# A change to a kernel

A Trainium2 kernel in raw Bass. Each change is traced through the code before it is run; then its result is given, and at the end why.

## The inputs

From the reference program:

~~~python
kernel_name = 'mk_conv_preact_d2_conv_nchw128_1a9ae1'
~~~

The reference program's inputs, by name, type and shape:

~~~text
x: float32 [16, 128, 64, 64]
L0_conv_g_pos: float32 [3, 128, 128, 3, 3]
L0_conv_g_neg: float32 [3, 128, 128, 3, 3]
L0_conv_bias: float32 [128]
L0_conv_input_factor: float32 []
L0_conv_output_factor: float32 []
L1_conv_Wq: float32 [64, 128]
L1_conv_Wk: float32 [64, 128]
L1_conv_Wv: float32 [64, 128]
L1_conv_B: float32 [64, 64]
L1_conv_Wm: float32 [128, 64]
~~~

## The kernel

This version passes the check below. Parts that the changes do not touch are left out, as marked.

~~~python
from contextlib import ExitStack
import concourse.bass as bass
from concourse import mybir
ALU = mybir.AluOpType
ACT = mybir.ActivationFunctionType
F32 = mybir.dt.float32
F16 = mybir.dt.float16
P = 128
B, H, W = 16, 64, 64
NP = 3
IC = 64
GROUP = 4
EPS = 1e-5
ROWS = 16
NG = H // ROWS
PX = ROWS * W
HALF = PX // 2
TP = ROWS // 2
PW = W + 2
STEPS = NG * NP
# ... lines 21 to 23 left out
ALPHA = 0.1 * C * C
KAPPA = 1023.0 / (LEVELS + ALPHA * LEVELS ** 3)
WSCALE = 64.0
STEP = 2.0 ** -8
ADC = C * 0.01 / STEP / (KAPPA * WSCALE)
CLIP = 16.0 / STEP
ROUND = 1.5 * 2.0 ** 23
ADC_SCALE = (2 * ADC, ADC, ADC)
ADC_ROUND = (2 * ROUND, ROUND, -ROUND)
ADC_CLIP = (2 * CLIP, CLIP, CLIP)
def conv_layers_kernel(nc, x, g_pos, g_neg, bias, in_factor, out_factor, Wq, Wk, Wv, Bm, Wm, out):
# ... lines 35 to 39 left out
    with ctx:
        def sb(name, shape, dt=F32):
            return ctx.enter_context(nc.sbuf_tensor(name, shape, dt))
        def sem(name):
            return ctx.enter_context(nc.semaphore(name))
        xs = [sb(f"xs{i}", [P, H * W]) for i in range(2)]
        x1 = sb("x1", [P, 2, H * W])
        fh = sb("fh", [P, H + 2, PW], F16)
        fl = sb("fl", [P, H + 2, PW], F16)
# ... lines 49 to 51 left out
        WH = sb("WH", [P, NP, 3, 4, P], F16)
        WL = sb("WL", [P, NP, 3, 4, P], F16)
        lv = [sb(f"lv{i}", [P, PX]) for i in range(2)]
# ... lines 55 to 71 left out
        zh = work("zh", F16, PX)
        zl = work("zl", F16, PX)
        ek = work("ek", F32, HALF)
# ... lines 75 to 86 left out
        rs = two("rs", [P, 1])
        sc1 = sb("sc1", [P, 1])
        bi1 = sb("bi1", [P, 1])
        bi2 = sb("bi2", [P, 1])
        wqkv = [sb(f"wqkv{i}", [P, 3 * IC], F16) for i in range(2)]
        eb2 = sb("eb2", [P, P])
        wmh = sb("wmh", [P, P], F16)
        wml = [sb(f"wml{i}", [P, P], F16) for i in range(2)]
# ... lines 95 to 100 stand in the diff
        outf = sb("outf", [P, 1])
        fin = sb("fin", [P, 1])
        CK = P * 9
        gp = x1[:, 0, 0:NP * CK]
# ... lines 105 to 113 stand in the diff
        loaded = [sem(f"loaded{g}") for g in range(NG)]
# ... lines 115 to 123 stand in the diff
        w_done = sem("w_done")
        zeroed = sem("zeroed")
        b_exp = sem("b_exp")
        small_turned = sem("small_turned")
        small_high = sem("small_high")
        small_done = sem("small_done")
        mid_ready = sem("mid_ready")
        m2_copied = sem("m2_copied")
# ... lines 132 to 137 stand in the diff
        biased = sem("biased")
        first_done = sem("first_done")
# ... lines 140 to 147 left out
        th_ready = sem("th_ready")
        tl_ready = sem("tl_ready")
        stats_in = [sem("stats_in0"), sem("stats_in1")]
# ... lines 151 to 155 left out
        gvar = [sem("gvar0"), sem("gvar1")]
        pool_step = [sem("pool_step0"), sem("pool_step1")]
        scale_made = sem("scale_made")
        scale_ready = sem("scale_ready")
        z_scale = sem("z_scale")
# ... lines 161 to 166 stand in the diff
        nd_ready = sem("nd_ready")
        rec_ready = sem("rec_ready")
# ... lines 169 to 175 left out
        def waits_apart(eng, *waits):
            values = [v if isinstance(v, int) else eng.to_reg(v) for _, v in waits]
# ... lines 178 to 183 stand in the diff
            eng.tensor_tensor(t[:, 0, rows, :], d[0], d[2], ALU.subtract)
# ... lines 185 to 203 stand in the diff
                cols = slice(g * PX, (g + 1) * PX)
                sp.dma_start(xs[parity][:, cols].rearrange("p (a n) -> p a n", a=1),
                             x_v[:, bass.ds(image, 1), cols]).then_inc(loaded[g], 16)
            def store(image, parity, k):
                sp.wait_ge(second_done, nth(image, NG, k))
                cols = slice(k * PX, (k + 1) * PX)
# ... lines 210 to 221 stand in the diff
            sp.dma_start(wqk_in[0:IC, :], Wq).then_inc(small_loaded, 16)
            sp.dma_start(wqk_in[IC:P, :], Wk).then_inc(small_loaded, 16)
            sp.dma_start(wv_in[0:IC, :], Wv).then_inc(small_loaded, 16)
            sp.wait_ge(zeroed, 1)
            sp.dma_start(bm_in[0:IC, 0:IC], Bm).then_inc(small_loaded, 16)
            sp.dma_start(bm_in[IC:P, IC:P], Bm).then_inc(small_loaded, 16)
            sp.dma_start(wm_in[:, 0:IC], Wm).then_inc(small_loaded, 16)
# ... lines 229 to 237 stand in the diff
                    load(p + 1, 1 - parity, NG - 1)
                for g in range(NG):
                    if nxt and g < NG - 1 and not (isinstance(p, int) and p + 2 >= B):
                        sp.wait_ge(first_done, nth(p, NG, g))
                        load(p + 2, parity, g)
                    if prev:
                        store(p - 1, 1 - parity, g)
            phases(sp, phase)
            for k in range(NG):
# ... lines 247 to 269 stand in the diff
                    wh, wl = WH[:, plane, y, j, :], WL[:, plane, y, j, :]
                    th, tl = TH[parity][:, j, rows, y:y + W], TL[parity][:, j, rows, y:y + W]
                    nc.tensor.matmul(out, wh, th, start=fresh and y == 0, stop=False,
                                     skip_group_check=True)
                    nc.tensor.matmul(out, wh, tl, start=False, stop=False, skip_group_check=True)
# ... lines 275 to 294 stand in the diff
                                 start=True, stop=True).then_inc(grouped[which], 1)
            def project(bank, cols, w):
                high, low = (t[:, cols * IC:(cols + 1) * IC] for t in wqkv)
                for m, (lhsT, rhs) in enumerate(((high, zh[w]), (low, zh[w]), (high, zl[w]))):
                    for h in range(2):
                        last = nc.tensor.matmul(bank[h * IC:(h + 1) * IC, :], lhsT,
                                                rhs[:, h * HALF:(h + 1) * HALF], start=m == 0,
                                                stop=m == 2, skip_group_check=True)
# ... lines 303 to 309 stand in the diff
                    pe.wait_ge(gvar[0], nth(image, 1, 0, -2))
                if w:
                    pe.wait_ge(rounded, STEPS * B)
                project(banks[w][0], 1, w)
                project(banks[w][1], 2, w).then_inc(kv_ready, 1)
            def numerator_denominator(image, k, w):
                pe.wait_ge(exp_ready, nth(image, NG, k))
                nc.tensor.matmul(banks[w][0], eb2[:, :], ek[w], start=True, stop=True)
                pe.wait_ge(ekv_ready, nth(image, NG, k))
                nc.tensor.matmul(banks[w][1], eb2[:, :], ekv[w], start=True, stop=True).then_inc(nd_ready, 1)
            def queries(image, k, w):
                pe.wait_ge(rec_ready, nth(image, NG, k))
                project(banks[w][0], 0, w).then_inc(q_ready, 1)
            def mix(image, k, w):
                pe.wait_ge(o_low, nth(image, NG, k))
                for h, src in ((0, sa[w]), (1, sbb[w])):
                    out = banks[w][1 - h]
# ... lines 327 to 373 stand in the diff
                b = q % 2
                if not (isinstance(image, int) and image == 0 and q < 2):
                    act.wait_ge(fl_ready, nth(image, NG, q - 2))
                    act.wait_ge(fh_ready, nth(image, NG, q - 2))
                nc.scalar.activation(lv[b][:, :], xs[parity][:, q * PX:(q + 1) * PX], ACT.Identity,
                                     bias=bi1[:, :], scale=sc1[:, :]).then_inc(leveled, 1)
            def cubic(image, q):
                b = q % 2
                act.wait_ge(quantised, nth(image, NG, q))
                nc.scalar.activation(lv[b][:, :], nn[:, :], ACT.Square).then_inc(squared, 1)
                act.wait_ge(squared, nth(image, NG, q))
                nc.scalar.activation(lv[b][:, :], lv[b][:, :], ACT.Identity, bias=KAPPA,
                                     scale=KAPPA * ALPHA).then_inc(cubed, 1)
# ... lines 387 to 391 left out
            def adc_round(p, n, first_image):
# ... lines 393 to 396 left out
                nc.scalar.activation(u[i][:, :, :].rearrange("p (t e) w -> p e t w", e=2),
                                     pairs[n % 3][:, :, :].rearrange("p e (t w) -> p e t w", w=W),
                                     ACT.Identity, bias=ADC_ROUND[i],
                                     scale=ADC_SCALE[i]).then_inc(rounded, 1)
# ... lines 401 to 403 left out
            def z_high(image, parity, k, w):
# ... lines 405 to 408 left out
                nc.scalar.activation(zh[w], x1[:, parity, k * PX:(k + 1) * PX], ACT.Identity,
                                     bias=bi2[:, :], scale=rs[1][:, :]).then_inc(zh_ready, 1)
            def exponent(image, k, w):
                act.wait_ge(kv_ready, nth(image, NG, k))
                nc.scalar.activation(ek[w], banks[w][0], ACT.Exp, scale=1.0 / WSCALE).then_inc(exp_ready, 1)
            def gated_high(image, k, w):
# ... lines 415 to 427 stand in the diff
                        add_bias(p, parity, n // NP)
                    if prev and cur and n in (3, 5, 7, 9):
                        z_high(p - 1, 1 - parity, (n - 3) // 2, 0)
                    if nxt and n >= 4 and n % 2 == 0:
                        level(p + 1, 1 - parity, (n - 4) // 2)
# ... lines 433 to 436 left out
                    if nxt and n >= 5 and n % 2 == 1:
                        cubic(p + 1, (n - 5) // 2)
                if not cur and prev:
                    for k in range(NG):
                        z_high(p - 1, 1 - parity, k, k)
                    for stage in (exponent, gated_high):
# ... lines 443 to 489 stand in the diff
                    c = 2 * g + h
                    last = nc.vector.bn_stats(st[:, c, :], src[:, c * HALF:(c + 1) * HALF])
                last.then_inc(stats_in[which], 1)
                if g == NG - 1:
                    waits_apart(dve, (stats_in[which], nth(image, NG, NG - 1)))
                    nc.vector.bn_aggr(mv[which][:, :], st[:, :, :].rearrange("p a b -> p (a b)")
                                      ).then_inc(aggregated[which], 1)
            def group_moments(which, image):
                dve.wait_ge(grouped[which], nth(image, 1, 0))
                nc.vector.bn_stats(gst[which][:, :], L[which][:, 0:GROUP]).then_inc(gstats[which], 1)
                waits_apart(dve, (gstats[which], nth(image, 1, 0)))
                nc.vector.bn_aggr(gmv[which][:, :], gst[which][:, :]).then_inc(gmean[which], 1)
                dve.wait_ge(gmean[which], nth(image, 1, 0))
                nc.vector.tensor_scalar(gv[which][:, :], L[which][:, GROUP:GROUP + 1], 1.0 / GROUP, gmv[which][:, 1:2],
                                        ALU.mult, ALU.add).then_inc(gvar[which], 1)
            def stats_x(image, parity, g):
                dve.wait_ge(loaded[g], nth(image, 16, 15))
                channel_stats(0, xs[parity], image, g)
            def quantise(image, q):
                b = q % 2
                dve.wait_ge(leveled, nth(image, NG, q))
                nc.vector.tensor_scalar(lv[b][:, :], lv[b][:, :], ROUND, ROUND - LEVELS, ALU.add, ALU.max
                                        ).then_inc(clip_lo, 1)
                dve.wait_ge(clip_lo, nth(image, NG, q))
                nc.vector.tensor_scalar(nn[:, :], lv[b][:, :], ROUND + LEVELS, ROUND, ALU.min, ALU.subtract
                                        ).then_inc(quantised, 1)
            def split_f(image, q):
# ... lines 517 to 523 left out
                rows = slice(1 + q * ROWS, 1 + (q + 1) * ROWS)
                nc.vector.tensor_scalar(fh[:, rows, 1:1 + W], lv[b][:, :].rearrange("p (r w) -> p r w", w=W),
                                        ROUND, ROUND, ALU.add, ALU.subtract).then_inc(fh_ready, 1)
            def rows_high(image, parity, g):
                dve.wait_ge(fh_ready, nth(image, NG, min(g + 1, NG - 1)))
                if not (isinstance(image, int) and image < 2):
                    dve.wait_ge(conv_ready, nth(image, STEPS, STEPS - 1, 2))
                winograd_rows(nc.vector, fh, TH[parity], g).then_inc(th_ready, 1)
            def mix_middle(p, n):
                pair, m = pairs[n % 3], m2
                dve.wait_ge(m2_copied, nth(p, STEPS, n))
# ... lines 535 to 548 stand in the diff
                                               op0=ALU.subtract, op1=ALU.add).then_inc(combined, 1)
                dve.wait_ge(combined, nth(p, NG, g))
                dve.wait_ge(biased, nth(p, NG, g))
                if g == 0 and not (isinstance(p, int) and p < 2):
# ... lines 553 to 564 left out
            def ratio(image, k, w):
                dve.wait_ge(nd_ready, nth(image, NG, k))
                nc.vector.reciprocal(rec[w], banks[w][0]).then_inc(rec_ready, 1)
                dve.wait_ge(rec_ready, nth(image, NG, k))
                nc.vector.tensor_tensor(rec[w], banks[w][1], rec[w], ALU.mult).then_inc(ratio_ready, 1)
# ... lines 570 to 579 left out
            def second_residual(image, parity, k, w):
                dve.wait_ge(mix_ready, nth(image, NG, k))
                for h in range(2):
                    xh = x1[:, parity, (2 * k + h) * HALF:(2 * k + h + 1) * HALF]
# ... lines 584 to 614 stand in the diff
                    if cur and n in (2, 3):
                        rows_high(p, parity, n)
                    if nxt and n in (5, 7, 9, 11):
                        quantise(p + 1, (n - 5) // 2)
                    if nxt and n in (6, 8, 10):
# ... lines 620 to 628 stand in the diff
                        ratio(p - 1, k, k)
                    for k in range(NG):
                        gate(p - 1, k, k)
                    for k in range(NG):
# ... lines 633 to 662 stand in the diff
                nc.gpsimd.tensor_copy(gin[which][:, GROUP:GROUP + 1], mv[which][:, 1:2]).then_inc(spread[which], 1)
            def inverse_std(which, image):
                s = pool_step[which]
                waits_apart(pool, (gvar[which], nth(image, 1, 0)))
                nc.gpsimd.tensor_scalar(rs[which][:, :], gv[which][:, :], EPS, None, ALU.add).then_inc(s, 1)
                pool.wait_ge(s, nth(image, 2, 0))
                nc.gpsimd.tensor_tensor(rs[which][:, :], rs[which][:, :], mhalf[:, :], ALU.pow).then_inc(s, 1)
            def scale_x(image):
# ... lines 671 to 678 left out
            def scale_z(image):
                inverse_std(1, image)
                waits_apart(pool, (pool_step[1], nth(image, 2, 1)))
                nc.gpsimd.tensor_scalar(bi2[:, :], gmv[1][:, 0:1], rs[1][:, :], -1.0, ALU.mult, ALU.mult
                                        ).then_inc(z_scale, 1)
# ... lines 684 to 696 stand in the diff
                                            ).then_inc(zl_ready, 1)
            def low_part(image, q):
                pool.wait_ge(fh_ready, nth(image, NG, q))
                rows = slice(1 + q * ROWS, 1 + (q + 1) * ROWS)
                if q == 0 and not (isinstance(image, int) and image == 0):
                    pool.wait_ge(tl_ready, nth(image, NG, NG - 1, 1))
                nc.gpsimd.tensor_tensor(fl[:, rows, 1:1 + W], lv[q % 2][:, :].rearrange("p (r w) -> p r w", w=W),
                                        fh[:, rows, 1:1 + W], ALU.subtract).then_inc(fl_ready, 1)
            def rows_low(image, parity, g):
                pool.wait_ge(fl_ready, nth(image, NG, min(g + 1, NG - 1)))
# ... lines 707 to 744 stand in the diff
_OUT = ((B, P, H, W), "float32")
# ... lines 746 to 761 left out
~~~

## The check

Each version is built for the chip and then run in the instruction-level simulator with its race detector on. The run must end, and the outputs must be finite and agree with the reference within bounds. A version can fail by a data race, a semaphore race, a deadlock, NaN or inf, wrong values, a read of memory that it has not written, or a refusal by the build. The simulator fills memory that was never written with NaN and refuses most reads of bytes that still belong to an earlier tile.

## Change 1, to the kernel above

~~~diff
--- before.py
+++ after.py
@@ -95,6 +95,7 @@
         ident = sb("ident", [P, P])
         gsum = sb("gsum", [P, P])
         mask = sb("mask", [P, GROUP])
+        mask_made = sem("mask_made")
         mhalf = sb("mhalf", [P, 1])
         bcol = sb("bcol", [P, 1])
         inf = sb("inf", [P, 1])
@@ -105,9 +106,8 @@
         gn = x1[:, 1, 0:NP * CK]
         ws = T[1][:, :, :, :, :].rearrange("p a b c d -> p (a b c d)")[:, 0:2 * 9 * 2 * P].bitcast(F32)
         ws = ws.rearrange("p (i y j c) -> p i y j c", i=NP, y=3, j=2)
-        wqk_in, wv_in, bm_in, wm_in = (u[0][:, :, :].rearrange("p r w -> p (r w)")[:, n * P:(n + 1) * P]
-                                       for n in range(4))
-        esum = lv[0][:, 0:3 * P].rearrange("p (y c) -> p y c", y=3)
+        wqk_in, wv_in, bm_in, wm_in = (x1[:, 1, NP * CK + n * P:NP * CK + (n + 1) * P] for n in range(4))
+        esum = ek[0][:, 0:3 * P].rearrange("p (y c) -> p y c", y=3)
         pairs = [ctx.enter_context(nc.psum_tensor(f"pair{i}", [P, 2, HALF], F32)) for i in range(3)]
         L = [ctx.enter_context(nc.psum_tensor(f"L{i}", [P, HALF], F32)) for i in range(2)]
         banks = [[t[:, :] for t in L]] + [[t[:, 0, :], t[:, 1, :]] for t in pairs]
@@ -115,9 +115,11 @@
         stored = [sem(f"stored{g}") for g in range(NG)]
         g_loaded = [sem(f"g_loaded{i}") for i in range(NP)]
         small_loaded = sem("small_loaded")
+        factors_loaded = sem("factors_loaded")
         pads_zero = sem("pads_zero")
         consts_made = sem("consts_made")
         const_step = sem("const_step")
+        w_diff = sem("w_diff")
         w_step = sem("w_step")
         w_turned = sem("w_turned")
         w_high = sem("w_high")
@@ -132,6 +134,7 @@
         mid_mixed = sem("mid_mixed")
         conv_ready = sem("conv_ready")
         rounded = sem("rounded")
+        clipped01 = sem("clipped01")
         clipped = sem("clipped")
         summed = sem("summed")
         combined = sem("combined")
@@ -161,6 +164,8 @@
         zf_ready = sem("zf_ready")
         zl_ready = sem("zl_ready")
         zh_ready = sem("zh_ready")
+        last_zf = sem("last_zf")
+        last_zl = sem("last_zl")
         kv_ready = sem("kv_ready")
         exp_ready = sem("exp_ready")
         ekv_ready = sem("ekv_ready")
@@ -178,6 +183,8 @@
             eng.wait_ge(consts_made, 1)
             for (s, _), v in zip(waits, values):
                 eng.wait_ge(s, v)
+        def turn_bank(n):
+            return pairs[n // 2][:, n % 2, :] if n < 6 else L[n % 2][:, :]
         def winograd_rows(eng, f, t, g):
             d = [f[:, g * ROWS + k:g * ROWS + k + ROWS - 1:2, :] for k in range(4)]
             rows = slice(g * TP, (g + 1) * TP)
@@ -185,19 +192,22 @@
             eng.tensor_tensor(t[:, 1, rows, :], d[1], d[2], ALU.add)
             eng.tensor_tensor(t[:, 2, rows, :], d[2], d[1], ALU.subtract)
             return eng.tensor_tensor(t[:, 3, rows, :], d[3], d[1], ALU.subtract)
+        def clip_plane(eng, n):
+            i = n % NP
+            return eng.tensor_scalar(u[i][:, :, :], u[i][:, :, :], ADC_ROUND[i] + ADC_CLIP[i],
+                                     ADC_ROUND[i] - ADC_CLIP[i], ALU.min, ALU.max)
         block = ctx.enter_context(nc.Block())
         def nth(image, per_image, m, back=0):
             return image * per_image + (m + 1 - back * per_image)
         def phases(eng, phase):
-            phase(-1, 1, False, False, True)
-            phase(0, 0, False, True, True)
-            phase(1, 1, True, True, True)
+            phase(0, 0, (False, False, True, True))
+            phase(1, 1, (False, True, True, True))
             with eng.Fori(2, B - 3, 2) as p:
-                phase(p, 0, True, True, True)
-                phase(p + 1, 1, True, True, True)
-            phase(B - 2, 0, True, True, True)
-            phase(B - 1, 1, True, True, False)
-            phase(B, 0, True, False, False)
+                phase(p, 0, (True, True, True, True))
+                phase(p + 1, 1, (True, True, True, True))
+            phase(B - 2, 0, (True, True, True, True))
+            phase(B - 1, 1, (True, True, True, False))
+            phase(B, 0, (True, True, False, False))
         @block.sync
         def _(sp):
             def load(image, parity, g):
@@ -210,12 +220,11 @@
                 sp.dma_start(out_v[:, bass.ds(image, 1), cols],
                              x1[:, parity, cols].rearrange("p (a n) -> p a n", a=1)
                              ).then_inc(stored[k], 16)
-            load(0, 0, 0)
-            for g in range(1, NG):
+            for g in range(NG):
                 load(0, 0, g)
-            sp.dma_start(bcol[:, :], bias.rearrange("(c a) -> c a", a=1)).then_inc(small_loaded, 16)
-            sp.dma_start(inf[:, :], in_factor.partition_broadcast(P)).then_inc(small_loaded, 16)
-            sp.dma_start(outf[:, :], out_factor.partition_broadcast(P)).then_inc(small_loaded, 16)
+            sp.dma_start(inf[:, :], in_factor.partition_broadcast(P)).then_inc(factors_loaded, 16)
+            sp.dma_start(bcol[:, :], bias.rearrange("(c a) -> c a", a=1)).then_inc(factors_loaded, 16)
+            sp.dma_start(outf[:, :], out_factor.partition_broadcast(P)).then_inc(factors_loaded, 16)
             for i in range(NP):
                 sp.dma_start(gp[:, i * CK:(i + 1) * CK], gp_v[:, i, :]).then_inc(g_loaded[i], 16)
                 sp.dma_start(gn[:, i * CK:(i + 1) * CK], gn_v[:, i, :]).then_inc(g_loaded[i], 16)
@@ -229,9 +238,8 @@
             sp.dma_start(wm_in[:, IC:P], Wm).then_inc(small_loaded, 16)
             for g in range(NG - 1):
                 load(1, 1, g)
-            def phase(p, parity, prev, cur, nxt):
-                if not cur and not prev:
-                    return
+            def phase(p, parity, images):
+                prev2, prev, cur, nxt = images
                 if nxt:
                     if prev:
                         sp.wait_ge(first_done, nth(p - 1, NG, NG - 1))
@@ -247,23 +255,25 @@
                 sp.wait_ge(stored[k], 16 * B)
         @block.tensor
         def _(pe):
-            pe.wait_ge(consts_made, 1)
-            for i in range(NP):
+            def turn_plane(i):
+                pe.wait_ge(w_step, 4 * (i + 1))
+                if i == NP - 1:
+                    pe.wait_ge(gvar[0], 1)
                 for y in range(3):
                     n = i * 3 + y
-                    pe.wait_ge(w_step, 5 * (i + 1))
-                    bank = pairs[n // 2 % 3][:, n % 2, :]
-                    if n >= 6:
-                        pe.wait_ge(w_done, n - 5)
+                    if n == 8:
+                        pe.wait_ge(w_done, 7)
                     d = gp[:, i * CK:(i + 1) * CK].rearrange("p (c y x) -> p y x c", y=3, x=3)
                     for j, src in enumerate((d[:, y, 0], ws[:, i, y, 0], ws[:, i, y, 1], d[:, y, 2])):
-                        last = nc.tensor.transpose(bank[:, j * P:(j + 1) * P], src, ident[:, :])
+                        last = nc.tensor.transpose(turn_bank(n)[:, j * P:(j + 1) * P], src, ident[:, :])
                     last.then_inc(w_turned, 1)
-            pe.wait_ge(small_loaded, 16 * 10)
-            nc.tensor.transpose(L[0][:, 0:P], wqk_in, ident[:, :])
-            nc.tensor.transpose(L[0][:, P:P + IC], wv_in[0:IC, :], ident[0:IC, 0:IC])
-            nc.tensor.transpose(L[1][:, 0:P], bm_in, ident[:, :])
-            nc.tensor.transpose(L[1][:, P:2 * P], wm_in, ident[:, :]).then_inc(small_turned, 1)
+            def turn_small():
+                pe.wait_ge(small_loaded, 16 * 7)
+                pe.wait_ge(w_done, 9)
+                nc.tensor.transpose(L[0][:, 0:P], wqk_in, ident[:, :])
+                nc.tensor.transpose(L[0][:, P:P + IC], wv_in[0:IC, :], ident[0:IC, 0:IC])
+                nc.tensor.transpose(L[1][:, 0:P], bm_in, ident[:, :])
+                nc.tensor.transpose(L[1][:, P:2 * P], wm_in, ident[:, :]).then_inc(small_turned, 1)
             def taps(out, plane, parity, g, j, fresh):
                 rows = slice(g * TP, (g + 1) * TP)
                 for y in range(3):
@@ -275,20 +285,26 @@
                     last = nc.tensor.matmul(out, wl, th, start=False, stop=y == 2,
                                             skip_group_check=True)
                 return last
-            def middle(p, parity, n, first_image):
+            def middle(p, parity, n, j, first_image):
                 g, i = divmod(n, NP)
-                if i == 0:
-                    pe.wait_ge(th_ready, nth(p, NG, g))
-                    pe.wait_ge(tl_ready, nth(p, NG, g))
-                if not first_image or n >= 3:
-                    pe.wait_ge(rounded, nth(p, STEPS, n - 3))
-                taps(pairs[n % 3][:, 0, :], i, parity, g, 1, True)
-                taps(pairs[n % 3][:, 1, :], i, parity, g, 2, True).then_inc(mid_ready, 1)
-            def outer(p, parity, n):
+                if j == 1:
+                    if i == 0:
+                        pe.wait_ge(th_ready, nth(p, NG, g))
+                        pe.wait_ge(tl_ready, nth(p, NG, g))
+                    if first_image and g == 0:
+                        pe.wait_ge(w_done, 3 * (i + 1))
+                    else:
+                        pe.wait_ge(rounded, nth(p, STEPS, n - 3))
+                last = taps(pairs[n % 3][:, j - 1, :], i, parity, g, j, True)
+                if j == 2:
+                    last.then_inc(mid_ready, 1)
+            def outer(p, parity, n, j):
                 g, i = divmod(n, NP)
-                pe.wait_ge(mid_mixed, nth(p, STEPS, n))
-                taps(pairs[n % 3][:, 0, :], i, parity, g, 0, False)
-                taps(pairs[n % 3][:, 1, :], i, parity, g, 3, False).then_inc(conv_ready, 1)
+                if j == 0:
+                    pe.wait_ge(mid_mixed, nth(p, STEPS, n))
+                last = taps(pairs[n % 3][:, j // 3, :], i, parity, g, j, False)
+                if j == 3:
+                    last.then_inc(conv_ready, 1)
             def group_stats(which, image):
                 pe.wait_ge(spread[which], nth(image, 1, 0))
                 nc.tensor.matmul(L[which][:, 0:GROUP + 1], gsum[:, :], gin[which][:, :],
@@ -303,7 +319,12 @@
                 return last
             def keys_values(image, k, w, nxt):
                 pe.wait_ge(zh_ready, nth(image, NG, k))
-                pe.wait_ge(zl_ready, nth(image, 2 * NG, 2 * k + 1))
+                if isinstance(image, int) and image == B - 1 and k % 2 == 0:
+                    pe.wait_ge(last_zl, k // 2 + 1)
+                elif isinstance(image, int) and image == B - 1:
+                    pe.wait_ge(zl_ready, nth(image, 2 * NG, k))
+                else:
+                    pe.wait_ge(zl_ready, nth(image, 2 * NG, 2 * k + 1))
                 if k and not w:
                     pe.wait_ge(second_done, nth(image, NG, k - 1))
                 if k == 0 and nxt:
@@ -327,47 +348,65 @@
                     nc.tensor.matmul(out, wmh[:, :], src, start=True, stop=False)
                     last = nc.tensor.matmul(out, wml[h][:, :], src, start=False, stop=True)
                 last.then_inc(mix_ready, 1)
-            def phase(p, parity, prev, cur, nxt):
+            def phase(p, parity, images):
+                prev2, prev, cur, nxt = images
                 first_image = isinstance(p, int) and p == 0
-                if first_image:
-                    pe.wait_ge(w_done, 9)
-                    pe.wait_ge(small_done, 1)
                 for n in range(STEPS):
                     k, late = divmod(n - LAYER2, 2)
                     second = prev and cur and n >= LAYER2
+                    if n == 0:
+                        have, o = prev, (p - 1, 1 - parity, STEPS - 1)
+                    else:
+                        have, o = cur, (p, parity, n - 1)
                     if cur:
-                        middle(p, parity, n, first_image)
-                    if second:
-                        queries(p - 1, k, 0) if late else keys_values(p - 1, k, 0, nxt)
-                    if n == 0 and prev:
-                        outer(p - 1, 1 - parity, STEPS - 1)
-                    elif n > 0 and cur:
-                        outer(p, parity, n - 1)
-                    if prev and n == 2:
-                        group_stats(1, p - 1)
+                        middle(p, parity, n, 1, first_image)
+                    if prev2 and n == 0:
+                        mix(p - 2, NG - 1, 0)
+                    if second and not late and k:
+                        mix(p - 1, k - 1, 0)
+                    if cur:
+                        middle(p, parity, n, 2, first_image)
+                    if first_image and n == 0:
+                        turn_plane(NP - 1)
                     if nxt and n == 3:
                         group_stats(0, p + 1)
                     if second:
-                        mix(p - 1, k, 0) if late else numerator_denominator(p - 1, k, 0)
-                if not cur and prev:
+                        queries(p - 1, k, 0) if late else keys_values(p - 1, k, 0, nxt)
+                    if have:
+                        outer(*o, 0)
+                    if prev and n == 2:
+                        group_stats(1, p - 1)
+                    if have:
+                        outer(*o, 3)
+                    if first_image and n == 1:
+                        turn_small()
+                    if second and not late:
+                        numerator_denominator(p - 1, k, 0)
+                if not cur:
                     for stage in (lambda i, k, w: keys_values(i, k, w, False), numerator_denominator, queries, mix):
                         for k in range(NG):
                             stage(p - 1, k, k)
+            pe.wait_ge(consts_made, 1)
+            group_stats(0, 0)
+            for i in range(NP - 1):
+                turn_plane(i)
             phases(pe, phase)
         @block.scalar
         def _(act):
-            for n in range(9):
-                act.wait_ge(w_turned, n + 1)
-                i, y = divmod(n, 3)
-                nc.scalar.activation(WH[:, i, y, :, :].rearrange("p j o -> p (j o)"), pairs[n // 2 % 3][:, n % 2, :],
-                                     ACT.Identity, scale=WSCALE).then_inc(w_high, 1)
-            act.wait_ge(small_turned, 1)
-            nc.scalar.activation(wqkv[0][:, :], L[0][:, 0:3 * IC], ACT.Identity, scale=WSCALE)
-            nc.scalar.activation(wmh[:, :], L[1][:, P:2 * P], ACT.Identity, scale=WSCALE).then_inc(small_high, 1)
-            act.wait_ge(zeroed, 2)
-            for h in range(2):
-                d = slice(h * IC, (h + 1) * IC)
-                nc.scalar.activation(eb2[d, d], L[1][d, d], ACT.Exp).then_inc(b_exp, 1)
+            def high_weights(i):
+                for y in range(3):
+                    n = 3 * i + y
+                    act.wait_ge(w_turned, n + 1)
+                    nc.scalar.activation(WH[:, i, y, :, :].rearrange("p j o -> p (j o)"), turn_bank(n),
+                                         ACT.Identity, scale=WSCALE).then_inc(w_high, 1)
+            def small_weights():
+                act.wait_ge(small_turned, 1)
+                nc.scalar.activation(wqkv[0][:, :], L[0][:, 0:3 * IC], ACT.Identity, scale=WSCALE)
+                nc.scalar.activation(wmh[:, :], L[1][:, P:2 * P], ACT.Identity, scale=WSCALE).then_inc(small_high, 1)
+                act.wait_ge(zeroed, 2)
+                for h in range(2):
+                    d = slice(h * IC, (h + 1) * IC)
+                    nc.scalar.activation(eb2[d, d], L[1][d, d], ACT.Exp).then_inc(b_exp, 1)
             def level(image, parity, q):
                 if q == 0:
                     act.wait_ge(scale_ready, nth(image, 1, 0))
@@ -415,13 +454,18 @@
                 act.wait_ge(o_ready, nth(image, NG, k))
                 nc.scalar.copy(sa[w][0:IC, :], rec[w][0:IC, :])
                 nc.scalar.copy(sbb[w][IC:P, :], rec[w][IC:P, :]).then_inc(o_high, 1)
-            def phase(p, parity, prev, cur, nxt):
+            def phase(p, parity, images):
+                prev2, prev, cur, nxt = images
                 first_image = isinstance(p, int) and p == 0
                 for n in range(STEPS):
                     k, late = divmod(n - LAYER2, 2)
                     second = prev and cur and n >= LAYER2
                     if cur:
                         copy_m2(p, n, first_image)
+                    if first_image and n == 0:
+                        high_weights(NP - 1)
+                    if first_image and n == 1:
+                        small_weights()
                     if second:
                         gated_high(p - 1, k, 0) if late else exponent(p - 1, k, 0)
                     if cur and n % NP == 2:
@@ -443,47 +487,49 @@
                         for k in range(NG):
                             stage(p - 1, k, k)
             act.wait_ge(consts_made, 1)
+            level(0, 0, 0)
+            level(0, 0, 1)
+            cubic(0, 0)
+            high_weights(0)
+            cubic(0, 1)
+            high_weights(1)
+            for q in range(2, NG):
+                level(0, 0, q)
+                cubic(0, q)
             phases(act, phase)
         @block.vector
         def _(dve):
-            nc.vector.memset(bm_in, 0.0).then_inc(zeroed, 1)
-            nc.vector.memset(eb2[:, :], 0.0).then_inc(zeroed, 1)
-            for h in range(2):
-                nc.vector.memset(wml[h][:, :], 0.0).then_inc(zeroed, 1)
-            for t in (fh, fl):
-                nc.vector.memset(t[:, :, :], 0.0).then_inc(pads_zero, 1)
-            for i in range(NP):
-                dve.wait_ge(g_loaded[i], 32)
-                gi = gp[:, i * CK:(i + 1) * CK]
-                d = gi.rearrange("p (c y x) -> p y x c", y=3, x=3)
-                nc.vector.tensor_tensor(gi, gi, gn[:, i * CK:(i + 1) * CK], ALU.subtract).then_inc(w_step, 1)
-                dve.wait_ge(w_step, 5 * i + 1)
+            def sum_weights(i):
+                dve.wait_ge(w_diff, i + 1)
+                d = gp[:, i * CK:(i + 1) * CK].rearrange("p (c y x) -> p y x c", y=3, x=3)
                 nc.vector.tensor_tensor(esum, d[:, :, 0, :], d[:, :, 2, :], ALU.add).then_inc(w_step, 1)
-                dve.wait_ge(w_step, 5 * i + 2)
+                dve.wait_ge(w_step, 4 * i + 1)
                 nc.vector.tensor_scalar(esum, esum, 0.5, None, ALU.mult).then_inc(w_step, 1)
-                dve.wait_ge(w_step, 5 * i + 3)
+                dve.wait_ge(w_step, 4 * i + 2)
                 for j in range(2):
                     nc.vector.scalar_tensor_tensor(out=ws[:, i, :, j, :], in0=d[:, :, 1, :], scalar=0.5 - j, in1=esum,
                                                    op0=ALU.mult, op1=ALU.add).then_inc(w_step, 1)
-                dve.wait_ge(w_step, 5 * i + 5)
-            for n in range(3 * NP):
-                i, y = divmod(n, 3)
-                dve.wait_ge(w_high, n + 1)
-                nc.vector.scalar_tensor_tensor(out=WL[:, i, y, :, :].rearrange("p j o -> p (j o)"),
-                                               in0=pairs[n // 2 % 3][:, n % 2, :], scalar=WSCALE,
-                                               in1=WH[:, i, y, :, :].rearrange("p j o -> p (j o)"),
-                                               op0=ALU.mult, op1=ALU.subtract).then_inc(w_done, 1)
-            dve.wait_ge(b_exp, 2)
-            dve.wait_ge(small_high, 1)
-            nc.vector.tensor_scalar(fin[:, :], outf[:, :], 2.0 * STEP, None, ALU.mult)
-            nc.vector.scalar_tensor_tensor(out=wqkv[1][:, :], in0=L[0][:, 0:3 * IC], scalar=WSCALE,
-                                           in1=wqkv[0][:, :], op0=ALU.mult, op1=ALU.subtract)
-            dve.wait_ge(zeroed, 4)
-            for h in range(2):
-                rows = slice(h * IC, (h + 1) * IC)
-                last = nc.vector.scalar_tensor_tensor(out=wml[h][rows, :], in0=L[1][rows, P:2 * P], scalar=WSCALE,
-                                                      in1=wmh[rows, :], op0=ALU.mult, op1=ALU.subtract)
-            last.then_inc(small_done, 1)
+                dve.wait_ge(w_step, 4 * i + 4)
+            def low_weights(i):
+                for y in range(3):
+                    n = 3 * i + y
+                    dve.wait_ge(w_high, n + 1)
+                    nc.vector.scalar_tensor_tensor(out=WL[:, i, y, :, :].rearrange("p j o -> p (j o)"),
+                                                   in0=turn_bank(n), scalar=WSCALE,
+                                                   in1=WH[:, i, y, :, :].rearrange("p j o -> p (j o)"),
+                                                   op0=ALU.mult, op1=ALU.subtract).then_inc(w_done, 1)
+            def small_low():
+                dve.wait_ge(b_exp, 2)
+                dve.wait_ge(small_high, 1)
+                nc.vector.tensor_scalar(fin[:, :], outf[:, :], 2.0 * STEP, None, ALU.mult)
+                nc.vector.scalar_tensor_tensor(out=wqkv[1][:, :], in0=L[0][:, 0:3 * IC], scalar=WSCALE,
+                                               in1=wqkv[0][:, :], op0=ALU.mult, op1=ALU.subtract)
+                dve.wait_ge(zeroed, 4)
+                for h in range(2):
+                    rows = slice(h * IC, (h + 1) * IC)
+                    last = nc.vector.scalar_tensor_tensor(out=wml[h][rows, :], in0=L[1][rows, P:2 * P], scalar=WSCALE,
+                                                          in1=wmh[rows, :], op0=ALU.mult, op1=ALU.subtract)
+                last.then_inc(small_done, 1)
             def channel_stats(which, src, image, g):
                 st = st12[which]
                 for h in range(2):
@@ -535,14 +581,13 @@
                 nc.vector.tensor_tensor(pair[:, 1, :], pair[:, 0, :], m[:, :], ALU.subtract)
                 nc.vector.tensor_tensor(pair[:, 0, :], pair[:, 0, :], m[:, :], ALU.add).then_inc(mid_mixed, 1)
             def clip(p, n):
-                i = n % NP
                 dve.wait_ge(rounded, nth(p, STEPS, n))
-                nc.vector.tensor_scalar(u[i][:, :, :], u[i][:, :, :], ADC_ROUND[i] - ADC_CLIP[i],
-                                        ADC_ROUND[i] + ADC_CLIP[i], ALU.max, ALU.min).then_inc(clipped, 1)
+                clip_plane(nc.vector, n).then_inc(clipped, 1)
             def finish_group(p, parity, g):
                 uu = [t[:, :, :].rearrange("p r w -> p (r w)") for t in u]
                 cols = slice(g * PX, (g + 1) * PX)
-                dve.wait_ge(clipped, nth(p, STEPS, NP * g + 2))
+                dve.wait_ge(clipped, nth(p, NG, g))
+                dve.wait_ge(clipped01, nth(p, 2 * NG, 2 * g + 1))
                 nc.vector.tensor_tensor(uu[1], uu[1], uu[2], ALU.add).then_inc(summed, 1)
                 dve.wait_ge(summed, nth(p, NG, g))
                 nc.vector.scalar_tensor_tensor(out=uu[1], in0=uu[0], scalar=ADC_ROUND[0], in1=uu[1],
@@ -584,31 +629,52 @@
                     last = nc.vector.scalar_tensor_tensor(out=xh, in0=banks[w][1 - h], scalar=1.0 / WSCALE,
                                                           in1=xh, op0=ALU.mult, op1=ALU.add)
                 last.then_inc(second_done, 1)
-            def phase(p, parity, prev, cur, nxt):
+            def last_z_low(image, parity, k):
+                dve.wait_ge(z_scale, nth(image, 1, 0))
+                nc.vector.tensor_scalar(lv[0][:, :], x1[:, parity, k * PX:(k + 1) * PX], rs[1][:, :], bi2[:, :],
+                                        ALU.mult, ALU.add).then_inc(last_zf, 1)
+                dve.wait_ge(last_zf, k // 2 + 1)
+                dve.wait_ge(zh_ready, nth(image, NG, k))
+                nc.vector.tensor_tensor(zl[k], lv[0][:, :], zh[k], ALU.subtract).then_inc(last_zl, 1)
+            def phase(p, parity, images):
+                prev2, prev, cur, nxt = images
+                p_is_first = isinstance(p, int) and p == 0
                 for n in range(STEPS):
                     k, late = divmod(n - LAYER2, 2)
                     second = prev and cur and n >= LAYER2
                     m, image, mpar = (n - 2, p, parity) if n >= 2 else (n - 2 + STEPS, p - 1, 1 - parity)
                     have = cur if n >= 2 else prev
                     whole = have and m % NP == NP - 1
+                    if prev2 and n == 0:
+                        second_residual(p - 2, parity, NG - 1, 0)
+                    if second and not late and k:
+                        second_residual(p - 1, 1 - parity, k - 1, 0)
                     if cur:
                         mix_middle(p, n)
                     if second:
                         gate(p - 1, k, 0) if late else weighted_values(p - 1, k, 0)
-                    if prev and n == 3:
-                        group_moments(1, p - 1)
-                    if nxt and n < NG:
-                        stats_x(p + 1, 1 - parity, n)
-                    if have:
+                    if whole:
                         clip(image, m)
                     if second and late:
                         gated_low(p - 1, k, 0)
                     if whole:
                         finish_group(image, mpar, m // NP)
-                    if second:
-                        second_residual(p - 1, 1 - parity, k, 0) if late else ratio(p - 1, k, 0)
+                    if second and not late:
+                        ratio(p - 1, k, 0)
                     if whole:
                         stats_x1(image, mpar, m // NP)
+                    if nxt and n < NG - 1:
+                        stats_x(p + 1, 1 - parity, n)
+                    if nxt and n == 2:
+                        stats_x(p + 1, 1 - parity, NG - 1)
+                    if prev and n == 2:
+                        group_moments(1, p - 1)
+                    if nxt and n == 3:
+                        group_moments(0, p + 1)
+                    if p_is_first and n == 0:
+                        low_weights(NP - 1)
+                    if p_is_first and n == 1:
+                        small_low()
                     if cur and n == 0:
                         split_f(p, 3)
                         rows_high(p, parity, 1)
@@ -620,9 +686,9 @@
                         split_f(p + 1, (n - 6) // 2)
                     if nxt and n == 9:
                         rows_high(p + 1, 1 - parity, 0)
-                    if nxt and n == 3:
-                        group_moments(0, p + 1)
-                if not cur and prev:
+                if not cur:
+                    for k in (0, 2):
+                        last_z_low(p - 1, 1 - parity, k)
                     for k in range(NG):
                         weighted_values(p - 1, k, k)
                     for k in range(NG):
@@ -633,30 +699,61 @@
                         gated_low(p - 1, k, k)
                     for k in range(NG):
                         second_residual(p - 1, 1 - parity, k, k)
+            nc.vector.memset(bm_in, 0.0).then_inc(zeroed, 1)
+            nc.vector.memset(eb2[:, :], 0.0).then_inc(zeroed, 1)
+            for h in range(2):
+                nc.vector.memset(wml[h][:, :], 0.0).then_inc(zeroed, 1)
+            for t in (fh, fl):
+                for r in (0, H + 1):
+                    nc.vector.memset(t[:, r, :], 0.0)
+                for c in (0, W + 1):
+                    last = nc.vector.memset(t[:, 1:H + 1, c:c + 1], 0.0)
+                last.then_inc(pads_zero, 1)
+            dve.wait_ge(const_step, 2)
+            nc.vector.tensor_reduce(mask[:, :], ident[:, :].rearrange("p (b j) -> p j b", j=GROUP),
+                                    mybir.AxisListType.X, ALU.add).then_inc(mask_made, 1)
+            for g in range(NG):
+                stats_x(0, 0, g)
+            group_moments(0, 0)
+            quantise(0, 0)
+            sum_weights(0)
+            split_f(0, 0)
+            quantise(0, 1)
+            low_weights(0)
+            split_f(0, 1)
+            sum_weights(1)
+            rows_high(0, 0, 0)
+            low_weights(1)
+            sum_weights(2)
+            quantise(0, 2)
+            split_f(0, 2)
+            quantise(0, 3)
             phases(dve, phase)
         @block.gpsimd
         def _(pool):
             c = const_step
             nc.gpsimd.memset(ident[:, :], 0.0).then_inc(c, 1)
-            nc.gpsimd.memset(gsum[:, :], 0.0).then_inc(c, 1)
-            nc.gpsimd.memset(mask[:, :], 0.0).then_inc(c, 1)
-            nc.gpsimd.memset(mhalf[:, :], -0.5).then_inc(c, 1)
-            pool.wait_ge(c, 4)
+            pool.wait_ge(c, 1)
             nc.gpsimd.affine_select(out=ident[:, :], in_=ident[:, :], compare_op=ALU.not_equal, fill=1.0,
                                     base=0, pattern=[[-1, P]], channel_multiplier=1).then_inc(c, 1)
+            nc.gpsimd.memset(mhalf[:, :], -0.5)
+            nc.gpsimd.memset(gsum[:, :], 1.0).then_inc(c, 1)
+            gs = gsum[:, :].rearrange("p (b j) -> p b j", j=GROUP)
+            pool.wait_ge(c, 3)
+            nc.gpsimd.affine_select(out=gs, in_=gs, compare_op=ALU.is_ge, fill=0.0, base=0,
+                                    pattern=[[-GROUP, P // GROUP], [0, GROUP]], channel_multiplier=1).then_inc(c, 1)
+            pool.wait_ge(c, 4)
+            nc.gpsimd.affine_select(out=gs, in_=gs, compare_op=ALU.is_ge, fill=0.0, base=GROUP - 1,
+                                    pattern=[[GROUP, P // GROUP], [0, GROUP]], channel_multiplier=-1).then_inc(c, 1)
             pool.wait_ge(c, 5)
-            iv = ident[:, :].rearrange("p (b j) -> p b j", j=GROUP)
-            gs = gsum[:, :].rearrange("p (b j) -> p b j", j=GROUP)
-            for j in range(GROUP):
-                for k in range(GROUP):
-                    nc.gpsimd.tensor_tensor(gs[:, :, j], gs[:, :, j], iv[:, :, k], ALU.add).then_inc(c, 1)
-                    pool.wait_ge(c, 6 + GROUP * j + k)
-            for k in range(P // GROUP):
-                nc.gpsimd.tensor_tensor(mask[:, :], mask[:, :], iv[:, k, :], ALU.add).then_inc(c, 1)
-                pool.wait_ge(c, 22 + k)
-            pool.wait_ge(small_loaded, 16 * 10)
+            pool.wait_ge(mask_made, 1)
+            pool.wait_ge(factors_loaded, 16 * 3)
             nc.gpsimd.tensor_scalar(inf[:, :], inf[:, :], LEVELS, None, ALU.mult).then_inc(consts_made, 1)
             pool.wait_ge(consts_made, 1)
+            def weight_difference(i):
+                pool.wait_ge(g_loaded[i], 32)
+                gi = gp[:, i * CK:(i + 1) * CK]
+                nc.gpsimd.tensor_tensor(gi, gi, gn[:, i * CK:(i + 1) * CK], ALU.subtract).then_inc(w_diff, 1)
             def spread_stats(which, image):
                 waits_apart(pool, (aggregated[which], nth(image, 1, 0)))
                 nc.gpsimd.tensor_scalar(gin[which][:, 0:GROUP], mask[:, :], mv[which][:, 0:1], None, ALU.mult)
@@ -684,13 +781,14 @@
             def z_low(image, parity, k, w):
                 for h in range(2):
                     c = 2 * k + h
-                    if c == 0:
+                    done = c if w == 0 else 2 * (k // 2) + h
+                    if done == 0:
                         waits_apart(pool, (z_scale, nth(image, 1, 0)))
                     else:
-                        waits_apart(pool, (zl_ready, nth(image, 2 * NG, c - 1)))
+                        waits_apart(pool, (zl_ready, nth(image, 2 * NG, done - 1)))
                     nc.gpsimd.tensor_scalar(zf[:, :], x1[:, parity, c * HALF:(c + 1) * HALF], rs[1][:, :],
                                             bi2[:, :], ALU.mult, ALU.add).then_inc(zf_ready, 1)
-                    pool.wait_ge(zf_ready, nth(image, 2 * NG, c))
+                    pool.wait_ge(zf_ready, nth(image, 2 * NG, done))
                     pool.wait_ge(zh_ready, nth(image, NG, k))
                     cols = slice(h * HALF, (h + 1) * HALF)
                     nc.gpsimd.tensor_tensor(zl[w][:, cols], zf[:, :], zh[w][:, cols], ALU.subtract
@@ -707,38 +805,72 @@
                 if not (isinstance(image, int) and image < 2):
                     pool.wait_ge(conv_ready, nth(image, STEPS, STEPS - 1, 2))
                 winograd_rows(nc.gpsimd, fl, TL[parity], g).then_inc(tl_ready, 1)
-            def phase(p, parity, prev, cur, nxt):
+            def phase(p, parity, images):
+                prev2, prev, cur, nxt = images
                 second = prev and cur
+                def clip(image, n):
+                    waits_apart(pool, (rounded, nth(image, STEPS, n)))
+                    clip_plane(nc.gpsimd, n).then_inc(clipped01, 1)
+                if prev:
+                    clip(p - 1, STEPS - 2)
                 if cur:
                     low_part(p, 3)
                 if prev:
                     spread_stats(1, p - 1)
                 if cur:
                     rows_low(p, parity, 2)
+                    clip(p, 0)
                 if nxt:
                     spread_stats(0, p + 1)
                 if prev:
                     scale_z(p - 1)
                 if second:
                     z_low(p - 1, 1 - parity, 0, 0)
+                if cur:
+                    clip(p, 1)
                 if nxt:
                     scale_x(p + 1)
                 if cur:
                     rows_low(p, parity, 3)
-                for q in range(1, NG):
-                    if second:
-                        z_low(p - 1, 1 - parity, q, 0)
-                    if nxt and q == NG - 1:
-                        rows_low(p + 1, 1 - parity, 0)
-                    if nxt:
-                        low_part(p + 1, q - 1)
+                if second:
+                    z_low(p - 1, 1 - parity, 1, 0)
+                if cur:
+                    clip(p, 3)
+                if nxt:
+                    low_part(p + 1, 0)
+                if cur:
+                    clip(p, 4)
+                if second:
+                    z_low(p - 1, 1 - parity, 2, 0)
+                if nxt:
+                    low_part(p + 1, 1)
+                if cur:
+                    clip(p, 6)
+                if second:
+                    z_low(p - 1, 1 - parity, 3, 0)
+                if cur:
+                    clip(p, 7)
+                if nxt:
+                    rows_low(p + 1, 1 - parity, 0)
+                    low_part(p + 1, 2)
+                if cur:
+                    clip(p, 9)
                 if nxt:
                     rows_low(p + 1, 1 - parity, 1)
-                if prev and not cur:
-                    for k in range(NG):
+                if not cur:
+                    for k in (1, 3):
                         z_low(p - 1, 1 - parity, k, k)
-            pool.wait_ge(small_done, 1)
+            spread_stats(0, 0)
+            scale_x(0)
+            weight_difference(0)
+            weight_difference(1)
             pool.wait_ge(pads_zero, 2)
+            low_part(0, 0)
+            weight_difference(2)
+            low_part(0, 1)
+            rows_low(0, 0, 0)
+            low_part(0, 2)
+            rows_low(0, 0, 1)
             phases(pool, phase)
 _INS = ["x", "L0_conv_g_pos", "L0_conv_g_neg", "L0_conv_bias", "L0_conv_input_factor", "L0_conv_output_factor",
         "L1_conv_Wq", "L1_conv_Wk", "L1_conv_Wv", "L1_conv_B", "L1_conv_Wm"]
~~~

### Trace

1. Hunks in order.
- New sem `mask_made`.
- `wqk_in..wm_in` move from `u[0]` to `x1[:, 1, 3456:3968]`; `esum` moves from `lv[0]` to `ek[0]`.
- New sems `factors_loaded`, `w_diff`, `clipped01`, `last_zf`, `last_zl`.
- `turn_bank`, `clip_plane`, and a four-flag `phases` without phase -1.
- SP splits the factor loads from `small_loaded`.
- PE: weight turning split by plane, `middle`/`outer` split by j, `mix` moved later.
- ACT: `high_weights`, `small_weights`, a preamble for image 0.
- DVE: split weight work, only plane 2 clipped, `second_residual` later, `last_z_low`, preamble.
- Pool: constants by `affine_select`, `weight_difference`, clips for planes 0 and 1, `z_low` counts, preamble.

2. Do the moved inputs fit? `NP * CK` = 3*1152 = 3456, plus 4*128 = 3968, within 4096. `gn` ends at 3456. `bm_in` is zeroed by DVE and SP waits `zeroed` 1; `wv_in` is read only on `[0:IC]`, which is loaded. `esum` needs 384 of `HALF` = 512 floats. The body of `work` is left out, so any aliasing of `ek[0]` cannot be checked.

3. Load counts. `small_loaded` gets Wq, Wk, Wv, two Bm and two Wm: 7, matching `16 * 7`. `factors_loaded` gets 3, matching Pool. DVE reads `outf` in `small_low` after its `waits_apart` on `consts_made`; ACT waits `consts_made` before using `bcol`. Both are covered.

4. Constants. `const_step`: ident memset 1, select 2, `gsum` memset 3, selects 4 and 5. The selects keep p-4b >= 0 and 3+4b-p >= 0, so `gsum` is ones in blocks of four. DVE waits 2, reduces ident over b and gives `mask[p, j]` = 1 where p%4 == j; Pool waits `mask_made` 1. DVE's first `consts_made` wait comes after that reduce, so no cycle forms.

5. Does the preamble block? Pool: `spread_stats(0,0)`, `scale_x(0)`, differences 0 and 1, `low_part(0,0)` (`fh_ready` 1), difference 2. DVE reaches `split_f(0,0)` after `sum_weights(0)`, which needs `w_diff` 1 only. ACT: levels 0 and 1, `cubic(0,0)`, `high_weights(0)`, `cubic(0,1)`; DVE has issued `quantise(0,1)` before `low_weights(0)`. `level(0,0,2)` waits `fl_ready` 1, which exists by then. `sum_weights(2)` needs `w_diff` 3, after `low_part(0,0)` only. PE turns plane i at `w_step` 4(i+1): 4 and 8. It completes.

6. Turn banks. n = 0..5 take `pairs` 0,0,1,1,2,2; n = 6, 7, 8 take L0, L1, L0. `L[0]` held `group_stats(0,0)`; plane 2 waits `gvar[0]` 1. n = 8 waits `w_done` 7, the end of n = 6. `middle` for image 0 waits `w_done` 3, 6, 9: `pairs[0]` is free at 2, `pairs[1]` at 4, `pairs[2]` at 6, and each wait also covers its plane of WH and WL.

7. Does plane 2 inside phase 0 deadlock? PE issues both middles of n = 0 and then turns; ACT does `copy_m2(0)` and then `high_weights(2)`; DVE does `mix_middle`, `stats_x`, then `low_weights(2)`. All agree. `gp` lies in `x1[:, 0]`, first overwritten by `finish_group` at n = 4, later on DVE than the `w_high` 9 wait. `ws` lies in `T[1]`, first overwritten for image 1, also later.

8. Nobody printed waits `small_done` now. Who orders `wqkv`, `wml`, `eb2` for PE in phase 1? `small_low` is at DVE n = 1 and itself waits `b_exp` and `small_high`; PE later waits `mid_mixed` from DVE. The Trainium skill's PSUM page says the ScalarE and VectorE queues are strict FIFO, so those later increments follow. `group_stats(0,1)` writes `L[0]` only after `aggregated` from DVE n = 2, past `small_low`.

9. Clips. Planes 0 and 1 are n = 0,1,3,4,6,7,9 and 10: eight, with 10 done at the next phase's start. `finish_group(g)` waits `clipped01` at 2g+2 and `clipped` at g+1. Min then max with lo < hi gives the same values. Is there a cycle? At DVE n = 7, clip 4 sits behind `low_part(p+1, 0)`, fed by `split_f` at n = 6. At n = 10, clip 7 sits behind `z_low(3)`, fed by `z_high` at ACT n = 9. At n = 4, clip 1 sits behind `z_low(0)`, fed at ACT n = 3. None closes. The waits in `adc_round` are left out; they are unchanged text, so if one counted `clipped` it would no longer match, which the print cannot decide.

10. Delayed mix. `mix(k-1)` runs at n = 4+2k, DVE takes `second_residual(k-1)` first at that n, and `keys_values(k)` waits `second_done`. For k = 3 it runs at n = 0 of the next phase. `group_stats(1)` at n = 2 needs statistics finished at DVE n = 1, after that residual, so L1 is free; L0 likewise through `stats_x` at n = 2. `sa` is rewritten by `gated_high(k)` only after `o_ready(k)`, which follows `q_ready(k)`, issued after that mix. SP's `store(p-1, 3)` is satisfied at n = 0 of phase p+1 and its following load is needed only at n = 2. The `stored` wait before x1 is reused is left out.

11. Last image. Phase B: `z_low` for k = 1, 3 has `done` = 0,1 and 2,3, so `zl_ready` grows 1..4; PE waits `nth(.., k)` = 2 and 4. DVE does k = 0, 2 with `last_zl` 1 and 2, matching `k // 2 + 1`. Is `lv[0]` free? `z_scale` for image B-1 comes after `low_part(B-1, 2)` on Pool, and ACT's `cubed` precedes `split_f`. `last_zf` orders the read, `zh_ready` the other operand.

12. Pads. Rows 0 and 65 plus columns 0 and 65 of rows 1..64 cover the border, one increment per tensor; Pool waits 2 before `low_part`, and the interior is written before it is read.

13. Weighing: no printed fault survives. The riskiest new access is the reuse of L0 and L1 by the late `mix` and the group statistics, closed by DVE's `second_residual` preceding the statistics that raise `spread`. What remains is the left-out `work` aliases and `adc_round` waits. The forecast is a pass.

Verdict before the run: it passes the check (chance of passing: 77 in 100).

### Result

The version failed with a semaphore race.

~~~text
SemaphoreRace: SP (I-73) increments semaphore 101:loaded0 from 16 to 32 and is not ordered after DVE (I-4955)'s wait for it >= 16, which can be met by SP (I-52) (incremented it to 16) and also by this update: on hardware the wait may pass after either.
~~~

## Trying a fix

SP raises `loaded0` to 16 with `load(0, 0, 0)`, I-52, and to 32 with `load(1, 1, 0)`, I-73. DVE I-4955 is `stats_x(0, 0, 0)`, waiting for `nth(0, 16, 15)` = 16. Between the two loads SP waits only for `zeroed` 1, which DVE raises before any statistics. So I-73 is ordered after neither that wait nor I-52's increments; issue order on SP does not order completions. The SP lines were there before. The change moves image 0's `stats_x` from phase -1, behind the weight work, to DVE's start, which likely exposed them. `loaded1` and `loaded2` have the same gap, and so has `loaded3`, because phase 0 skips the `first_done` wait when `prev` is false. A repair must put SP behind all four DVE waits. `stats_in[0]` reaches 4 only after them, so one wait ahead of the image 1 loads serves all.

~~~diff
--- before.py
+++ after.py
@@ -237,4 +237,5 @@
             sp.dma_start(wm_in[:, 0:IC], Wm).then_inc(small_loaded, 16)
             sp.dma_start(wm_in[:, IC:P], Wm).then_inc(small_loaded, 16)
+            sp.wait_ge(stats_in[0], NG)
             for g in range(NG - 1):
                 load(1, 1, g)
~~~

Each `stats_in[0]` increment follows its `loaded[g]` wait on DVE, so all image 1 loads, phase 0's fourth included, come after the waits for 16. DVE needs only image 0's loads and `const_step` 2 to reach count 4, and SP has already issued every weight load, so no cycle forms. DVE's later increments follow the four counted ones. The remaining risk is a second fault that the first one hid, in the left-out waits or aliases. Chance of passing: 77 in 100.

The patched version failed with a data race.

~~~text
RaceCondition: Single-core race (core 0)
WRITE(lv0) without proper synchronization with prior op READ(lv0) which is DVE instruction #2056, but this WRITE is only synchronized with DVE instructions through #2055.
Prior Instruction I-6543 : DVE TensorTensor wait:S[zh_ready]>=61 out=[dt.float16@zl_set:[[1024, 128], [1, 1024]]] in=[dt.float32@lv0_set:[[1024, 128], [1, 1024]], dt.float16@zh_set:[[1024, 128], [1, 1024]]] op=AluOpType.subtract  update:S[last_zl]++1
[cut]
~~~

### A second try, on top of the first

The run shows the first fault gone: no semaphore race on `loaded0`, and another fault it hid now shows. The message is cut. I-6543, DVE instruction 2056, is the subtract in `last_z_low` for k = 0: `zh_ready` >= 61 is 15 * 4 + 1 for image B - 1, it reads `lv[0]`, and it raises `last_zl` to 1. The unsynchronised write is then the k = 2 call's `tensor_scalar` into the same `lv[0]`. That call waits `z_scale`, long met, and only afterwards `last_zf` 2, so nothing makes the write wait for instruction 2056; DVE program order is no fence here. Change 1 added this helper, and step 11 asked only whether `lv[0]` was free before the first call. A repair can make the k = 2 write wait for `last_zl` 1. `esum` and Pool's `zf`, reused alike, already have such waits.

~~~diff
--- before.py
+++ after.py
@@ -633,4 +633,6 @@
             def last_z_low(image, parity, k):
                 dve.wait_ge(z_scale, nth(image, 1, 0))
+                if k:
+                    dve.wait_ge(last_zl, k // 2)
                 nc.vector.tensor_scalar(lv[0][:, :], x1[:, parity, k * PX:(k + 1) * PX], rs[1][:, :], bi2[:, :],
                                         ALU.mult, ALU.add).then_inc(last_zf, 1)
~~~

For k = 2 the new wait is for `last_zl` 1, raised by the subtract that read `lv[0]`, so the rewrite follows that read. For k = 0 nothing changes. The counting increment comes earlier on the same queue and needs only `zh_ready` 61, so no cycle arises, and the second increment follows the wait. The remaining risk is in the last phase behind this point, above all the left-out places of `zl[2]` and its neighbours. Chance of passing: 82 in 100.

The patched version passed the check.

The runs confirm both waits: the first removed the `loaded0` race, the second the `lv0` race, and the patched version passes, though not run on a chip. It cures both faults. The first try's "A repair must put SP behind all four DVE waits" is stricter than the rule: a wait on SP for `loaded[g]` 16 ahead of each image 1 load would also do, because the new increments would then follow the counted ones. Given up is overlap: `load(1, 1, 0)` waits for all four `stats_in[0]` counts where a wait for `g + 1` would serve each load, and k = 2's `tensor_scalar` waits for k = 0's subtract; writing `lv[1]` for k = 2 is another place to mend.

## Why change 1 failed

Where nothing before a wait has shown the waiting engine that the counted increments have landed, an increment that the wait did not count, and that can also meet it, must follow that wait or the increments it counted; `load(1, 1, 0)` followed neither. Before the change, image 0's statistics came after `b_exp` and `small_high`, which hang on `small_loaded` 160. The runs shown do not tell how the checker judged that order. Change 1 puts the statistics ahead of those waits. The Trainium skill's DMA page says that when two DMAs in flight share one semaphore, early engine completions of the later one can fill the count before the earlier one has fully landed, so on a chip DVE could read stale `xs[0]`. Second rule: on DVE, a rewrite of a buffer by an instruction that does not itself read it must be ordered by a wait or an explicit drain after its last reader, and the check asks this on the same engine too.

The trace in hindsight. No step visited `loaded[g]`. Step 3, headed load counts, counted only `small_loaded` and `factors_loaded`. Step 5 ran the preamble for deadlock and passed over `stats_x(0, 0, g)`, though moving it ahead of every weight wait is a main reordering of the change. Writing SP's order beside it, `load(0, 0, g)`, `sp.wait_ge(zeroed, 1)`, `load(1, 1, g)`, would have shown two increments able to meet DVE's wait for 16.

Step 11 asked whether `lv[0]` is free, but only against earlier users, not between the helper's own two calls. The second run showed that this reuse fails by itself once the first fault is gone, and the patched version adds the wait on `last_zl`.

Step 13's "no printed fault survives" was therefore false.

To carry over. When a wait on a DMA semaphore moves earlier, list every later DMA that increments that semaphore and find the issuer's wait that holds it until the consumer's wait has passed or until the increments which that wait counts have all arrived; do this even when the two DMAs fill different buffers. When a new helper is called twice, check its second call's writes against its first call's reads.
